# A change to a kernel

A Trainium2 kernel in Tile for eight cores. Each change is traced through the code before it is run; then its result is given, and at the end why.

## The inputs

From the reference program:

~~~python
kernel_name = 'mk_macaron_d1_jaxref_r4_291074'
~~~

The reference program's inputs, by name, type and shape, before any split over the cores:

~~~text
L0_attn_hidden_states: bfloat16 [2, 1024, 512]
L0_attn_W_in: bfloat16 [512, 4640]
L0_attn_b_in: bfloat16 [4640]
L0_attn_conv_w: bfloat16 [2560, 4]
L0_attn_conv_b: bfloat16 [2560]
L0_attn_A_log: bfloat16 [32]
L0_attn_D_param: bfloat16 [32]
L0_attn_dt_bias: bfloat16 [32]
L0_attn_norm_w: bfloat16 [2048]
L0_attn_W_out: bfloat16 [2048, 512]
L0_attn_b_out: bfloat16 [512]
L0_attn_mup_vector: bfloat16 [4640]
L0_ffn_gate_w: bfloat16 [8, 512]
L0_ffn_expert_w: bfloat16 [8, 512, 512]
L0_ffn_expert_b: bfloat16 [8, 512]
~~~

## The kernel

This version passes the check below.

~~~python
from concourse import bass, mybir
from concourse.libnrt import (
    PhysicalAddress,
    get_dma_mask_from_physical,
    logical_to_physical_core_id,
)
BF = mybir.dt.bfloat16
F32 = mybir.dt.float32
ACT = mybir.ActivationFunctionType
OP = mybir.AluOpType
EPS = 1e-5
E, D, H = 8, 512, 32
NZ, NX, NCH = 16, 20, 36
def input_shard_spec():
    return {"L0_attn_hidden_states": ("core_a", ("core_b", "hbm"), None)}
def _peer(arm, rank):
    logical = arm.logical - arm.logical % 8 + rank
    phys = logical_to_physical_core_id(logical, arm.node_id_4, trn_type="TRN2")
    return PhysicalAddress.from_phys(phys), get_dma_mask_from_physical(arm.pa.phys, phys)
def _mask_from(arm, rank):
    logical = arm.logical - arm.logical % 8 + rank
    phys = logical_to_physical_core_id(logical, arm.node_id_4, trn_type="TRN2")
    return get_dma_mask_from_physical(phys, arm.pa.phys)
def _bits(m):
    return bin(m).count("1")
def kernel(tc, ins, outs):
    with (
        tc.sbuf_pool(name="const", bufs=1) as cp,
        tc.sbuf_pool(name="big", bufs=1) as bp,
        tc.sbuf_pool(name="work", bufs=2) as wp,
        tc.psum_pool(name="ps", bufs=4) as pp,
    ):
        with tc.manual_schedule(engines={mybir.EngineType.PE}):
            _body(tc, ins, outs, cp, bp, wp, pp)
def _body(tc, ins, outs, cp, bp, wp, pp):
    nc = tc.nc
    out = outs[0]
    v, s, g, t = nc.vector, nc.scalar, nc.gpsimd, nc.tensor
    pid = nc.vector.partition_id()
    count = [0]
    def psum(shape, dt=F32, tag=None):
        if tag is None:
            tag = "my"[count[0] % 2]
            count[0] += 1
        return pp.tile(shape, dt, name="ps_" + tag, tag="ps_" + tag)
    q = nc.sync
    xin = cp.tile([128, 2, D], BF, name="xin")
    for c in range(2):
        q.dma_start(out=xin[:, c], in_=ins["L0_attn_hidden_states"][0, c * 128 : (c + 1) * 128])
    gw8 = cp.tile([8, D], BF, name="gw8")
    q.dma_start(out=gw8[:], in_=ins["L0_ffn_gate_w"][:, :])
    we = bp.tile([128, E, 4, D], BF, name="we")
    def load_expert(e):
        q.dma_start(out=we[:, e], in_=ins["L0_ffn_expert_w"][e].rearrange("(k p) o -> p k o", p=128))
    load_expert(0)
    load_expert(1)
    eb = cp.tile([8, D], BF, name="eb")
    q.dma_start(out=eb[:], in_=ins["L0_ffn_expert_b"][:, :])
    load_expert(2)
    load_expert(3)
    rows = cp.tile([128, 128], BF, name="rows")
    v.memset(rows[:], 0.0)
    ROW_B, ROW_M, ROW_CB, ROW_N = 0, 36, 72, 92
    q.dma_start(out=rows[0:36], in_=ins["L0_attn_b_in"][0:4608].rearrange("(r c) -> r c", c=128))
    q.dma_start(out=rows[36:72], in_=ins["L0_attn_mup_vector"][0:4608].rearrange("(r c) -> r c", c=128))
    q.dma_start(out=rows[72:92], in_=ins["L0_attn_conv_b"][:].rearrange("(r c) -> r c", c=128))
    q.dma_start(out=rows[92:108], in_=ins["L0_attn_norm_w"][:].rearrange("(r c) -> r c", c=128))
    cwr = cp.tile([NX, 128, 4], BF, name="cwr")
    q.dma_start(out=cwr[:], in_=ins["L0_attn_conv_w"][:, :].rearrange("(r c) k -> r c k", c=128))
    load_expert(4)
    load_expert(5)
    hb = cp.tile([128, 5, H], BF, name="hb")
    for i, src in enumerate(
        (
            ins["L0_attn_b_in"][4608:4640],
            ins["L0_attn_mup_vector"][4608:4640],
            ins["L0_attn_dt_bias"][:],
            ins["L0_attn_A_log"][:],
            ins["L0_attn_D_param"][:],
        )
    ):
        q.dma_start(out=hb[:, i], in_=src.partition_broadcast(128))
    load_expert(6)
    load_expert(7)
    w_in = ins["L0_attn_W_in"]
    wx = bp.tile([128, 4, 2592], BF, name="wx")
    for c0, c1 in ((2048, 2592), (0, 512), (512, 1024), (1024, 1536), (1536, 2048)):
        q.dma_start(out=wx[:, :, c0:c1], in_=w_in[:, 2048 + c0 : 2048 + c1].rearrange("(k p) c -> p k c", p=128))
    s.preload_act_table_set("natural_log_exp_and_others")
    gat = bp.tile([128, 7, 2, D], BF, name="gat")
    halo_in = cp.tile([3, D], BF, name="halo_in")
    st_in = bp.tile([128, 3, 512], BF, name="st_in")
    dec_in = cp.tile([128, 2, 8], F32, name="dec_in")
    ident = cp.tile([128, 128], BF, name="ident")
    g.memset(ident[:], 0.0)
    g.affine_select(ident[:], ident[:], [[-1, 128]], OP.not_equal, 1.0, base=0, channel_multiplier=1)
    onesb = cp.tile([128, 128], BF, name="onesb")
    g.memset(onesb[:], 1.0)
    epsc = cp.tile([128, 1], F32, name="epsc")
    g.memset(epsc[:], EPS)
    upper = cp.tile([128, 128], F32, name="upper")
    g.memset(upper[:], 1.0)
    g.affine_select(upper[:], upper[:], [[1, 128]], OP.is_ge, 0.0, base=0, channel_multiplier=-1)
    ones = cp.tile([128, 128], F32, name="ones")
    g.memset(ones[:], 1.0)
    causal = cp.tile([128, 128], BF, name="causal")
    g.memset(causal[:], 0.0)
    g.affine_select(causal[:], causal[:], [[1, 128]], OP.is_ge, -30000.0, base=0, channel_multiplier=-1)
    tri = cp.tile([128, 32], BF, name="tri")
    place = cp.tile([128, 224], BF, name="place")
    g.memset(place[:], 0.0)
    for i in range(4):
        P = slice(i * 32, i * 32 + 32)
        g.tensor_copy(tri[P], causal[P, P])
        g.tensor_copy(place[P, 96:128], ident[P, P])
    mean_w = cp.tile([128, 128], BF, name="mean_w")
    g.memset(mean_w[:], 1.0 / 256)
    sel = cp.tile([128, 4, 32], BF, name="sel")
    g.memset(sel[:], 1.0)
    g.affine_select(sel[:], sel[:], [[-32, 4], [0, 32]], OP.is_ge, 0.0, base=-28, channel_multiplier=1)
    g.affine_select(sel[:], sel[:], [[32, 4], [0, 32]], OP.is_ge, 0.0, base=31, channel_multiplier=-1)
    flags = cp.tile([128, 8, 4], F32, name="flags")
    g.memset(flags[:], 0.0)
    fv = flags[:].rearrange("p (b k) d -> p b k d", b=2)
    g.memset(fv[:, :, 1:, 0], 1.0)
    for d in range(1, 4):
        g.memset(fv[:, :, : 4 - d, d], 1.0)
    pre = bp.tile([128, 2, 560], BF, name="pre")
    g.memset(pre[:], 1.0)
    rpre = pre[:, :, 0:256].rearrange("p c (g s) -> p c g s", s=32)
    lpre = pre[:, :, 256:512].rearrange("p c (g s) -> p c g s", s=32)
    g.memset(lpre[:, :, :, 27:32], 0.0)
    g.memset(rpre[:, :, :, 24:27], -30000.0)
    g.memset(rpre[:, :, :, 27:28], 0.0)
    for r in range(1, 4):
        for pre_, sign in ((lpre, 1), (rpre, -1)):
            ap = pre_[:, :, :, 23 + r]
            g.affine_select(
                ap, ap, [[0, 2], [0, 8]], OP.is_ge, 0.0, base=-32 * r if sign > 0 else 32 * r - 1, channel_multiplier=sign
            )
    g.memset(gat[:], 0.0)
    cc_cm = tc.collective(
        replica_groups=[list(range(8))], shared_outs=[halo_in[:], st_in[:], gat[:], dec_in[:]], sems=7
    )
    cc = cc_cm.__enter__()
    idle = bp.tile([128, 512], BF, name="idle", tag="cfar")
    v.memset(idle[:], 0.0)
    pins = {"six": [], "silu": [], "late": []}
    stage = ["six"]
    def act6(*a, **k):
        i = s.activation(*a, **k)
        pins[stage[0]].append(i.ins)
        return i
    NOSYNC = mybir.DependencyInfo(mybir.DependencyClass.NoSync, mybir.DependencyReason.DATA)
    def table(name, earlier):
        load = s.preload_act_table_set(name)
        for i in earlier:
            tc.add_manual_dep(load.ins, i.name, NOSYNC, reason="table set")
        return load.ins
    def behind(load, ins_list):
        for i in ins_list:
            tc.add_manual_dep(i, load.name, NOSYNC, reason="table set")
    SYNC = mybir.DependencyInfo(mybir.DependencyClass.Sync, mybir.DependencyReason.DATA)
    normed, aggr, rstd, early, copied = [], [], [], [], []
    def layernorm(src, dst):
        with tc.high_priority():
            return _layernorm(src, dst)
    def centred(src, dst):
        with tc.high_priority():
            return _layernorm(src, dst, False)
    def _layernorm(src, dst, scaled=True):
        st = wp.tile([128, 6], F32, name="ln_st")
        i = v.bn_stats(st[:], src)
        if aggr:
            tc.add_manual_dep(i.ins, aggr[-1].ins.name, NOSYNC, reason="chunks in turn")
        mv = wp.tile([128, 2], F32, name="ln_mv")
        aggr.append(v.bn_aggr(mv[:], st[:]))
        if len(copied) == 1:
            tc.add_manual_dep(aggr[-1].ins, copied[0].ins.name, NOSYNC, reason="chunks in turn")
        if not scaled:
            aggr.append(v.tensor_scalar(dst, src, mv[:, 0:1], None, OP.subtract))
        ls = wp.tile([128, 1], F32, name="ln_ls")
        i = act6(ls[:], mv[:, 1:2], ACT.Ln, bias=epsc[:])
        for j in rstd[-1:] + (early if rstd else early[:1]):
            tc.add_manual_dep(i.ins, j.ins.name, NOSYNC, reason="chunks in turn")
        if rstd:
            early.clear()
        rs = wp.tile([128, 1], F32, name="ln_rs")
        rstd.append(act6(rs[:], ls[:], ACT.Exp, scale=-0.5))
        if scaled:
            normed.append(v.tensor_scalar(dst, src, mv[:, 0:1], rs[:], OP.subtract, OP.mult))
        return mv, rs
    def transpose4(dst, src, on_act=False):
        ps = psum([128, 4, 128], BF)
        for k in range(4):
            t.transpose(ps[:, k], src[:, k * 128 : (k + 1) * 128], ident[:])
        if on_act:
            early.append(act6(dst, ps[:], ACT.Copy))
        else:
            copied.append(v.tensor_copy(dst, ps[:]))
    def warm(n):
        for _ in range(n):
            ps = psum([128, 512])
            t.matmul(ps[:], idle[:, :128], idle[:], start=True, stop=True)
    class Moe:
        def __init__(self, c, src, first):
            self.c, self.src, self.first = c, src, first
            self.acc_in = src
            self.gx, self.gbc = gx[:, c], gbc[:, c]
            self.lt = None
        def raw(self):
            self.lt = wp.tile([128, 4, 128], BF, name="moe_lt", tag="bw")
            transpose4(self.lt[:], self.src, on_act=True)
        def inputs(self):
            xh = wp.tile([128, D], BF, name="moe_xh")
            self.mv, self.rs = centred(self.src, xh[:])
            self.hrs = wp.tile([128, 1], F32, name="moe_hrs")
            v.tensor_scalar(self.hrs[:], self.rs[:], 0.5, None, OP.mult)
            self.xh = xh
        def turn(self):
            self.xt = wp.tile([128, 4, 128], BF, name="moe_xt")
            with tc.high_priority():
                transpose4(self.xt[:], self.xh[:])
        def gates(self):
            with tc.high_priority():
                self._gates()
        def _gates(self):
            lt = self.lt or self.xt
            lg = psum([128, 8])
            for k in range(4):
                t.matmul(lg[:], lt[:, k], gwt[:, k], start=k == 0, stop=k == 3)
            if self.first:
                ls = wp.tile([128, 8], F32, name="moe_ls")
                nm = wp.tile([128, 1], F32, name="moe_nm")
                v.tensor_scalar(nm[:], self.mv[:, 0:1], -1.0, None, OP.mult)
                v.scalar_tensor_tensor(ls[:], sgw[:], nm[:], lg[:], OP.mult, OP.add)
            else:
                ls = lg
            top = wp.tile([128, 8], F32, name="moe_top")
            v.max(top[:], ls[:])
            neg = wp.tile([128, 1], F32, name="moe_neg")
            v.tensor_scalar(neg[:], top[:, 0:1], self.rs[:], -1.0, OP.mult, OP.mult)
            ex = wp.tile([128, 8], F32, name="moe_ex")
            act6(ex[:], ls[:], ACT.Exp, bias=neg[:], scale=self.rs[:])
            gt = wp.tile([128, 8], F32, name="moe_gt")
            sm = wp.tile([128, 1], F32, name="moe_sm")
            v.scalar_tensor_tensor(gt[:], ls[:], top[:, 1:2], ex[:], OP.is_ge, OP.mult, accum_out=sm[:])
            rc = wp.tile([128, 1], F32, name="moe_rc")
            v.reciprocal(rc[:], sm[:])
            self.gb = wp.tile([128, 2, 8], BF, name="moe_gb")
            v.tensor_scalar(self.gb[:, 1], gt[:], rc[:], self.hrs[:], OP.mult, OP.mult)
            self.last = v.tensor_scalar(self.gb[:, 0], gt[:], rc[:], 0.5, OP.mult, OP.mult)
            if self.first or self.c == 0:
                self.gt = wp.tile([128, 8], F32, name="moe_gf")
                v.tensor_scalar(self.gt[:], gt[:], rc[:], self.hrs[:], OP.mult, OP.mult)
        def rows(self):
            gp = psum([16, 128], BF)
            t.transpose(gp[:], self.gb[:].rearrange("p a e -> p (a e)"), ident[:])
            self.gtt = wp.tile([16, 128], BF, name="moe_gtt")
            act6(self.gtt[:], gp[:], ACT.Copy)
        def spread(self, es, pool=()):
            n = len(es)
            ps = psum([128, n, 128])
            for j, e in enumerate(es):
                t.matmul(ps[:, j], ident[:16, 8 + e : 9 + e].to_broadcast([16, 128]), self.gtt[:], start=True, stop=True)
            act6(self.gbc[:, es[0] : es[0] + n], ps[:], ACT.Copy)
            for e in es:
                (g if e in pool else v).tensor_tensor(
                    self.gx[:, e], self.xt[:], self.gbc[:, e].unsqueeze(1).to_broadcast([128, 4, 128]), OP.mult
                )
        def gated(self, es, cols=slice(0, D), dst=None, between=None):
            n = cols.stop - cols.start
            ps = psum([128, n])
            t.matmul(ps[:], self.gtt[:8], eb[:, cols], start=True, stop=False)
            for e in es:
                for k in range(4):
                    t.matmul(
                        ps[:], self.gx[:, e, k], we[:, e, k, cols], start=False, stop=e == es[-1] and k == 3,
                    )
                if between and e in between:
                    between[e]()
            v.tensor_tensor(xa[self.c][:, cols] if dst is None else dst, ps[:], self.acc_in[:, cols], OP.add)
        def expert(self, e, hold=False, mid=None):
            ps = psum([128, D])
            for k in range(4):
                t.matmul(ps[:], self.xt[:, k], we[:, e, k], start=k == 0, stop=k == 3)
                if mid and k == 1:
                    mid()
            def evacuate():
                self.evac = v.scalar_tensor_tensor(
                    xa[self.c][:], ps[:], self.gt[:, e : e + 1], self.acc_in, OP.mult, OP.add
                )
                self.acc_in = xa[self.c][:]
            if hold:
                return evacuate
            evacuate()
    xa = [bp.tile([128, D], F32, name="xa%d" % c) for c in range(2)]
    gx = bp.tile([128, 2, E, 4, 128], BF, name="gx", tag="ee")
    gbc = bp.tile([128, 2, E, 128], BF, name="gbc", tag="cdec")
    m1 = [Moe(c, xin[:, c], True) for c in range(2)]
    warm(4)
    gwt = cp.tile([128, 4, 8], BF, name="gwt")
    sgw = cp.tile([128, 8], F32, name="sgw")
    with tc.high_priority():
        m1[0].raw()
        m1[1].raw()
        ps = psum([128, 4, 8], BF)
        for k in range(4):
            t.transpose(ps[:, k], gw8[:, k * 128 : (k + 1) * 128], ident[:8, :8])
        early.append(act6(gwt[:], ps[:], ACT.Copy))
    m1[0].inputs()
    m1[0].turn()
    warm(1)
    with tc.high_priority():
        ps = psum([128, 8])
        for k in range(4):
            t.matmul(ps[:], onesb[:], gwt[:, k], start=k == 0, stop=k == 3)
        early.append(act6(sgw[:], ps[:], ACT.Copy))
    m1[0].gates()
    m1[1].inputs()
    m1[0].expert(0, mid=m1[1].turn)
    m1[1].gates()
    m1[1].expert(0)
    m1[0].expert(1)
    m1[1].expert(1)
    anchor = m1[1].evac.ins.name
    for m in m1:
        m.expert(2)
    m1[1].rows()
    m1[0].rows()
    m1[0].expert(3)
    m1[1].spread(range(4, 8))
    m1[1].expert(3)
    m1[0].spread(range(4, 8))
    def late(i):
        tc.add_manual_dep(i.ins, anchor, NOSYNC, reason="parameters wait")
    m1[1].gated(range(4, 8))
    ps = psum([128, 128], BF)
    t.transpose(ps[:], rows[:], ident[:])
    pv = cp.tile([128, 128], F32, name="pv")
    v.tensor_copy(pv[:], ps[:])
    cwk = cp.tile([NX, 4, 128], BF, name="cwk")
    late(v.tensor_copy(cwk[:], cwr[:].rearrange("r c k -> r k c")))
    ps = psum([128, 4, NX], BF)
    for k in range(4):
        t.transpose(ps[:, k], cwk[:, k], ident[:NX, :NX])
    cw = cp.tile([128, NX, 4], BF, name="cw")
    v.tensor_tensor(
        cw[:],
        ps[:].rearrange("p k r -> p r k"),
        pv[:, ROW_M + NZ : ROW_M + NCH].unsqueeze(2).to_broadcast([128, NX, 4]),
        OP.mult,
    )
    i32 = place[:, 96:128]
    dgb = bp.tile([128, 4, 4, 128], BF, name="dgb")
    for i in range(4):
        g.tensor_tensor(
            dgb[:, i],
            ident[:].unsqueeze(1).to_broadcast([128, 4, 128]),
            cw[:, 16 + i].unsqueeze(2).to_broadcast([128, 4, 128]),
            OP.mult,
        )
    dgx = bp.tile([128, 16, 4, 32], BF, name="dgx")
    for i in range(0, 16, 4):
        g.tensor_tensor(
            dgx[:, i : i + 4].rearrange("p a k c -> p (a k) c"),
            i32.unsqueeze(1).to_broadcast([128, 16, 32]),
            cw[:, i : i + 4].rearrange("p a k -> p (a k)").unsqueeze(2).to_broadcast([128, 16, 32]),
            OP.mult,
        )
    cws = cp.tile([128, NX], F32, name="cws")
    v.tensor_reduce(cws[:], cw[:], mybir.AxisListType.X, OP.add)
    cb = cp.tile([128, NX], F32, name="cb")
    v.tensor_tensor(cb[:], cws[:], pv[:, ROW_B + NZ : ROW_B + NCH], OP.mult)
    v.tensor_tensor(cb[:], cb[:], pv[:, ROW_CB : ROW_CB + NX], OP.add)
    cbx = cp.tile([128, 4, 4], F32, name="cbx")
    for a in range(4):
        for r in range(4):
            g.tensor_copy(
                cbx[a * 32 : a * 32 + 32, :, r].rearrange("p (f u) -> p f u", u=2),
                cb[r * 32 : r * 32 + 32, 0:16].rearrange("p (f a u) -> p f a u", f=2, u=2)[:, :, a],
            )
    zb = cp.tile([128, NZ], F32, name="zb")
    v.tensor_tensor(zb[:], pv[:, ROW_B : ROW_B + NZ], pv[:, ROW_M : ROW_M + NZ], OP.mult)
    vf = cp.tile([128, 4], F32, name="vf")
    late(v.tensor_copy(vf[:], flags[:, bass.ds(pid, 1), :].rearrange("p a d -> p (a d)")))
    vs = vf[:, 1:4]
    vm1 = cp.tile([128, 1], F32, name="vm1")
    v.tensor_scalar(vm1[:], vf[:, 0:1], -1.0, None, OP.add)
    hb0 = cp.tile([128, NX], F32, name="hb0")
    v.tensor_scalar(hb0[:, 0:4], pv[:, ROW_B + NZ + 16 : ROW_B + NCH], vm1[:], None, OP.mult)
    v.tensor_scalar(hb0[:, 4:20], pv[:, ROW_B + NZ : ROW_B + NZ + 16], vm1[:], None, OP.mult)
    bsum = cp.tile([128, 4], F32, name="bsum")
    late(v.tensor_reduce(bsum[:], ident[:].rearrange("p (b q) -> p q b", q=4), mybir.AxisListType.X, OP.add))
    bhi = cp.tile([128, 1], F32, name="bhi")
    late(
        v.tensor_reduce(
            bhi[:], ident[:].rearrange("p (b s) -> p b s", s=32)[:, :, 24:28], mybir.AxisListType.XY, OP.add
        )
    )
    v.tensor_scalar(bsum[:], bsum[:], bhi[:], None, OP.max)
    bmask = bp.tile([128, 4, 128], BF, name="bmask", tag="stAb")
    late(v.tensor_copy(bmask[:], bsum[:].unsqueeze(2).to_broadcast([128, 4, 128])))
    dtb = cp.tile([128, H], F32, name="dtb")
    late(v.tensor_tensor(dtb[:], hb[:, 0], hb[:, 1], OP.mult))
    v.tensor_tensor(dtb[:], dtb[:], hb[:, 2], OP.add)
    nega = cp.tile([128, H], F32, name="nega")
    act6(nega[:], hb[:, 3], ACT.Exp)
    v.tensor_scalar(nega[:], nega[:], -1.0, None, OP.mult)
    xt = bp.tile([128, 4, 262], BF, name="xt")
    XS = (slice(0, 128), slice(131, 259))
    xhs = []
    def norm_chunk(c):
        xh = wp.tile([128, D], BF, name="m_xh", tag="moe_xh")
        layernorm(xa[c][:], xh[:])
        xhs.append(xh)
    def hsmall(name):
        return bp.tile([128, 2, H], F32, name=name)
    lw, dt, dA, lnd, wexp = map(hsmall, ("lw", "dt", "dA", "lnd", "wexp"))
    u, au, ew = map(hsmall, ("u", "au", "ew"))
    cv = bp.tile([128, 2, 2, H], F32, name="cv")
    rem = bp.tile([128, 2, 2, H], F32, name="rem")
    rowsT = bp.tile([128, 2, 2, 2, 128], BF, name="rowsT")
    lT = rowsT[:, :, 0]
    rT = bp.tile([128, 2, 2, 4, 128], BF, name="rT", tag="rT")
    cdec = bp.tile([128, 2, 2, 4, 128], BF, name="cdec", tag="cdec")
    dec = bp.tile([128, 2, 8], F32, name="dec")
    ee = bp.tile([128, 2, 2, 4, 4, 128], BF, name="ee", tag="ee")
    def dt_of(c):
        with tc.high_priority():
            _dt_of(c)
    def _dt_of(c):
        dtp = psum([128, H])
        for k in range(4):
            t.matmul(dtp[:], xt[:, k, XS[c]], wx[:, k, 2560:2592], start=k == 0, stop=k == 3)
        v.tensor_tensor(u[:, c], dtp[:], hb[:, 1], OP.mult)
        v.tensor_tensor(u[:, c], u[:, c], dtb[:], OP.add)
        v.scalar_tensor_tensor(au[:, c], u[:, c], -1.0, u[:, c], OP.mult, OP.max)
        act6(au[:, c], au[:, c], ACT.Exp, scale=-1.0)
        v.tensor_scalar(ew[:, c], au[:, c], 1.0, None, OP.add)
        act6(lw[:, c], ew[:, c], ACT.Ln)
        v.scalar_tensor_tensor(au[:, c], ew[:, c], -1.0, au[:, c], OP.add, OP.subtract)
        v.tensor_tensor(lw[:, c], lw[:, c], au[:, c], OP.subtract)
        v.scalar_tensor_tensor(dt[:, c], u[:, c], 0.0, lw[:, c], OP.max, OP.add)
        v.tensor_tensor(dA[:, c], dt[:, c], nega[:], OP.mult)
        v.tensor_scalar(dA[:, c], dA[:, c], -88.0, None, OP.max)
        v.tensor_scalar(lnd[:, c], dt[:, c], 6e-20, None, OP.max)
        act6(lnd[:, c], lnd[:, c], ACT.Ln)
    def gq(ap):
        return ap.rearrange("p (g q) -> p g q", q=4)
    def cumsum(c):
        with tc.high_priority():
            _cumsum(c)
    def _cumsum(c):
        csp = psum([128, 2, H], tag="m")
        t.matmul(csp[:, 0], upper[:], dA[:, c], start=True, stop=True)
        t.matmul(csp[:, 1], ones[:], dA[:, c], start=True, stop=True)
        v.tensor_copy(cv[:, c, 0], csp[:, 0])
        v.tensor_tensor(cv[:, c, 1], lnd[:, c], csp[:, 0], OP.subtract)
        def part(i):
            return pre[:, c, i * 4 : i * 4 + 536].rearrange("p (w x) -> p w x", w=2)[:, :, 0:256].rearrange(
                "p w (g s) -> p w g s", s=32
            )[:, :, :, 0:4]
        full, left = (x[:, c].rearrange("p w (g q) -> p w g q", q=4) for x in (cv, rem))
        v.tensor_copy(part(0), full)
        v.tensor_tensor(left, full, part(0), OP.subtract)
        v.tensor_copy(part(1), left)
        v.tensor_tensor(left, left, part(1), OP.subtract)
        v.tensor_copy(part(2), left)
        act6(rpre[:, c, :, 28:32], gq(cv[:, c, 0]), ACT.Exp)
        v.tensor_tensor(wexp[:, c], cv[:, c, 1], csp[:, 1], OP.add)
        act6(wexp[:, c], wexp[:, c], ACT.Exp)
    turned = {}
    def turn_rows(c):
        with tc.high_priority():
            _turn_rows(c)
    def _turn_rows(c):
        ps = psum([128, 2, 2, 128], BF, tag="m")
        for hf in range(2):
            t.transpose(ps[:, 0, hf], lpre[:, c, hf * 4 : hf * 4 + 4].rearrange("p a b -> p (a b)"), ident[:])
            t.transpose(ps[:, 1, hf], rpre[:, c, hf * 4 : hf * 4 + 4].rearrange("p a b -> p (a b)"), ident[:])
        v.tensor_copy(rowsT[:, c], ps[:])
        for hf in range(2):
            turned[c] = v.tensor_tensor(
                rT[:, c, hf],
                rowsT[:, c, 1, hf].unsqueeze(1).to_broadcast([128, 4, 128]),
                bmask[:],
                OP.mult,
            )
    def scores(c, hf, tag="y"):
        dps = []
        for q4 in range(4):
            P = slice(q4 * 32, q4 * 32 + 32)
            dps.append(psum([128, 4, 128], tag=tag))
            t.matmul(dps[q4][:], lT[P, c, hf], rT[P, c, hf], start=True, stop=False, skip_group_check=True)
        for b in range(4):
            for q4 in range(4):
                P = slice(q4 * 32, q4 * 32 + 32)
                t.matmul(
                    dps[q4][:, :, b * 32 : b * 32 + 32], place[P, 96 - b * 32 : 224 - b * 32],
                    tri[P].unsqueeze(1).to_broadcast([32, 4, 32]),
                    start=False, stop=b == 3, skip_group_check=True,
                )
        for q4 in range(4):
            act6(ee[:, c, hf, q4], dps[q4][:], ACT.Exp)
    xb = bp.tile([128, NX, 259], BF, name="xb")
    order = [16, 17, 18, 19] + list(range(16))
    def wx_tile(i, k):
        return wx[:, k, order[i] * 128 : order[i] * 128 + 128]
    def proj_b(i, mid=None):
        ps = psum([128, 4, 128], tag="m")
        for j in range(4):
            for k in range(4):
                t.matmul(ps[:, j], wx_tile(i + j, k), xt[:, k, XS[1]], start=k == 0, stop=k == 3)
            if mid and j == 1:
                mid()
        act6(xb[:, i : i + 4, 131:259], ps[:], ACT.Copy)
    def proj_a(i, tag="m"):
        n = min(3, NX - i)
        ps = psum([128, 3, 131], tag=tag)
        for j in range(n):
            for k in range(4):
                t.matmul(ps[:, j], wx_tile(i + j, k), xt[:, k, 0:131], start=k == 0, stop=k == 3)
        if i < 6:
            act6(xb[:, i : i + n, 3:131], ps[:, :n, 0:128], ACT.Copy)
        else:
            v.tensor_copy(xb[:, i : i + n, 3:131], ps[:, :n, 0:128])
        v.scalar_tensor_tensor(
            xb[:, i : i + n, 0:3], ps[:, :n, 128:131], vf[:, 0:1],
            hb0[:, i : i + n].unsqueeze(2).to_broadcast([128, n, 3]), OP.mult, OP.add,
        )
    norm_chunk(1)
    wz = bp.tile([128, 4, 2048], BF, name="wz")
    for c0 in range(0, 2048, 512):
        i = q.dma_start(out=wz[:, :, c0 : c0 + 512], in_=w_in[:, c0 : c0 + 512].rearrange("(k p) c -> p k c", p=128))
        tc.add_manual_dep(i.ins, normed[-1].ins.name, SYNC, reason="the halo leaves first")
    wo = bp.tile([128, 16, D], BF, name="wo")
    wo_src = ins["L0_attn_W_out"][:, :].rearrange("(t p) o -> p t o", p=128)
    for i in range(0, 16, 8):
        q.dma_start(out=wo[:, i : i + 8], in_=wo_src[:, i : i + 8])
    bo = cp.tile([128, D], BF, name="bo")
    q.dma_start(out=bo[:], in_=ins["L0_attn_b_out"][:].partition_broadcast(128))
    for arm in tc.SwitchCoreId([mybir.EngineType.Pool], n=128):
        me = arm.logical % 8
        pa, mask = _peer(arm, me // 4 * 4 + (me + 1) % 4)
        cc.remote_dma(
            halo_in[:], xhs[0][125:128], remote_sem=cc.sems[0], pid=pa.pnc, routing_id=pa.rid, dma_engine_mask=mask
        )
        cc.wait_inc(
            cc.sems[0], _bits(_mask_from(arm, me // 4 * 4 + (me + 3) % 4)), acquire=[halo_in[:]], expected_ns=2500
        )
    dd = bp.tile([128, 2, 4, 32], BF, name="dd")
    for a in range(4):
        P = slice(a * 32, a * 32 + 32)
        for f in range(2):
            g.tensor_tensor(
                dd[P, f],
                i32[P].unsqueeze(1).to_broadcast([32, 4, 32]),
                hb[P, 4, f * 16 + a * 4 : f * 16 + a * 4 + 4].unsqueeze(2).to_broadcast([32, 4, 32]),
                OP.mult,
            )
    m1[0].gated(range(4, 8), between={6: lambda: transpose4(xt[:, :, XS[1]], xhs[0][:])})
    norm_chunk(0)
    dt_of(1)
    proj_b(0)
    proj_b(4)
    proj_b(8)
    transpose4(xt[:, :, XS[0]], xhs[1][:])
    proj_b(12, lambda: cumsum(1))
    hp = psum([128, 4, 4], BF, tag="m")
    for k in range(4):
        t.transpose(hp[:, k, 0:3], halo_in[:, k * 128 : (k + 1) * 128], ident[:3, :3])
    with tc.high_priority():
        v.tensor_copy(xt[:, :, 128:131], hp[:, :, 0:3])
    dt_of(0)
    proj_b(16)
    turn_rows(1)
    proj_a(0)
    proj_a(3)
    scores(1, 0)
    cumsum(0)
    proj_a(6)
    scores(1, 1)
    turn_rows(0)
    proj_a(9)
    proj_a(12)
    scores(0, 0)
    scores(0, 1, "m")
    proj_a(15, "y")
    proj_a(18, "y")
    to_silu = table("silu_and_others", pins["six"])
    stage[0] = "silu"
    ssd = bp.tile([128, 4 * 2592], BF, name="ssd", tag="wx")
    xtok = ssd[:, 0:4096].rearrange("p (c n) -> p c n", c=2)
    zs = ssd[:, 4096:8192].rearrange("p (c t i) -> p c t i", c=2, t=NZ)
    btok = ssd[:, 8192:8704].rearrange("p (c n) -> p c n", c=2)
    xs = bp.tile([128, NX, 256], BF, name="xs")
    def conv_bc(i):
        ps = psum([128, 2, 256])
        for j in range(2):
            for k in range(4):
                t.matmul(ps[:, j], dgb[:, i + j, k], xb[:, i + j, k : k + 256], start=k == 0, stop=k == 3)
        for j in range(2):
            act6(xs[:, 16 + i + j], ps[:, j], ACT.Silu, bias=cb[:, 16 + i + j : 17 + i + j])
    GR = [slice(i * 32, i * 32 + 32) for i in range(4)]
    def conv_quad(f, u, tag):
        ps = [psum([128, 256], tag=tag) for _ in range(4)]
        for k in range(4):
            for a in range(4):
                for r in range(4):
                    i = f * 8 + 2 * a + u
                    t.matmul(
                        ps[r][GR[a]], dgx[GR[r], i, k], xb[GR[r], 4 + i, k : k + 256],
                        start=k == 0, stop=k == 3, skip_group_check=True,
                    )
        for r in range(4):
            act6(xs[:, f * 8 + u * 4 + r], ps[r][:], ACT.Silu, bias=cbx[:, f * 2 + u, r : r + 1])
    def z_pair(i, tag=None):
        ps = psum([128, 2, 256], tag=tag)
        for j in range(2):
            for k in range(4):
                t.matmul(
                    ps[:, j].rearrange("p (c n) -> p c n", c=2), wz[:, k, (i + j) * 128 : (i + j + 1) * 128],
                    xt[:, k].rearrange("p (c n) -> p c n", c=2)[:, :, 0:128], start=k == 0, stop=k == 3,
                )
        for j in range(2):
            act6(
                zs[:, :, i + j], ps[:, j].rearrange("p (c n) -> p c n", c=2), ACT.Silu,
                scale=pv[:, ROW_M + i + j : ROW_M + i + j + 1], bias=zb[:, i + j : i + j + 1],
            )
    def tok_major(c, tiles, dst):
        ps = psum([128, len(tiles), 128], BF)
        for j, i in enumerate(tiles):
            t.transpose(ps[:, j], xs[:, i, c * 128 : c * 128 + 128], ident[:])
        v.tensor_copy(*(dst(ps) if callable(dst) else (dst, ps[:].rearrange("p a b -> p (a b)"))))
    gs = bp.tile([128, 4, 2, 2, 128], BF, name="gs", tag="dgb")
    def cross():
        gps = [psum([128, 2, 2, 128]) for _ in range(4)]
        for c in range(2):
            for hf in range(2):
                for q4 in range(4):
                    P = slice(q4 * 32, q4 * 32 + 32)
                    sl = slice(c * 128, c * 128 + 128)
                    t.matmul(gps[q4][:, c, hf], xs[P, 16 + hf, sl], xs[P, 18 + hf, sl], start=True, stop=True)
        for q4 in range(4):
            v.tensor_copy(gs[:, q4], gps[q4][:])
    def mix(c):
        return [
            v.tensor_tensor(
                ee[:, c, hf, q4], ee[:, c, hf, q4],
                gs[:, q4, c, hf].unsqueeze(1).to_broadcast([128, 4, 128]), OP.mult,
            )
            for hf in range(2)
            for q4 in range(4)
        ]
    def decays(c):
        for hf in range(2):
            cps = psum([128, 4, 128])
            t.matmul(cps[:], sel[:].rearrange("p a b -> p (a b)"), rT[:, c, hf], start=True, stop=True)
            v.tensor_copy(dec[:, c, hf * 4 : hf * 4 + 4], cps[:, :, 127])
            v.tensor_tensor(
                cdec[:, c, hf], xs[:, 18 + hf, c * 128 : c * 128 + 128].unsqueeze(1).to_broadcast([128, 4, 128]),
                cps[:], OP.mult,
            )
    def xtok_quad(f, u):
        for c in range(2):
            def views(ps):
                o = xtok[:, c, f * 1024 : f * 1024 + 1024].rearrange("p (a x) -> p a x", a=4)
                return (
                    o[:, :, u * 128 : u * 128 + 128].rearrange("p a (r i) -> p r a i", r=4),
                    ps[:].rearrange("p r (a i) -> p r a i", a=4),
                )
            tok_major(c, range(f * 8 + u * 4, f * 8 + u * 4 + 4), views)
    conv_bc(0)
    conv_bc(2)
    z_pair(0)
    conv_quad(0, 0, "m")
    conv_quad(0, 1, "y")
    for c in range(2):
        tok_major(c, (16, 17), btok[:, c])
    decays(1)
    xtok_quad(0, 0)
    conv_quad(1, 0, "m")
    decays(0)
    dsend = bp.tile([128, 8], F32, name="dsend")
    v.tensor_tensor(dsend[:], dec[:, 0], dec[:, 1], OP.mult)
    for arm in tc.SwitchCoreId([mybir.EngineType.Pool], n=128):
        me = arm.logical % 8
        total = 0
        for d in range(1, 3):
            pa, mask = _peer(arm, me // 4 * 4 + (me + 4 - d) % 4)
            cc.remote_dma(
                dec_in[:, d - 1], dsend[:], remote_sem=cc.sems[5], pid=pa.pnc, routing_id=pa.rid, dma_engine_mask=mask
            )
            total += _bits(_mask_from(arm, me // 4 * 4 + (me + d) % 4))
        cc.wait_inc(cc.sems[5], total, acquire=[dec_in[:]], expected_ns=2500)
    wst = bp.tile([128, 3, 8], F32, name="wst")
    v.tensor_scalar(wst[:, 1], dec_in[:, 0], vs[:, 1:2], None, OP.mult)
    v.tensor_scalar(wst[:, 2], dec_in[:, 0], vs[:, 2:3], None, OP.mult)
    v.tensor_tensor(wst[:, 2], wst[:, 2], dec_in[:, 1], OP.mult)
    xtok_quad(0, 1)
    conv_quad(1, 1, "y")
    cross()
    xtok_quad(1, 0)
    z_pair(2)
    xtok_quad(1, 1)
    z_pair(4, "y")
    def xh_tok(c, h):
        return xtok[:, c, h * 64 : h * 64 + 64]
    stAb = bp.tile([128, 8, 64], BF, name="stAb", tag="stAb")
    stsend = bp.tile([128, 3, 512], BF, name="stsend")
    sacc = bp.tile([128, 8, 64], F32, name="sacc")
    def b64(ap):
        return ap.unsqueeze(2).to_broadcast([128, 8, 64])
    bws = []
    for c in range(2):
        bw = wp.tile([128, 8, 4, 32], BF, name="bw")
        weighed = g.tensor_tensor(
            bw[:],
            btok[:, c].rearrange("p (g s) -> p g s", s=32).unsqueeze(2).to_broadcast([128, 8, 4, 32]),
            gq(wexp[:, c]).unsqueeze(3).to_broadcast([128, 8, 4, 32]),
            OP.mult,
        )
        bws.append(bw)
    def state(c):
        ps = psum([128, 8, 64])
        for h in range(H):
            hf, q4, q_ = h // 16, h // 4 % 4, h % 4
            t.matmul(
                ps[q4 * 32 : q4 * 32 + 32, hf * 4 + q_], bws[c][:, h // 4, q_], xh_tok(c, h),
                start=h // 4 < 4 and q_ == 0, stop=True, skip_group_check=True,
            )
        return ps
    sp = [state(0), state(1)]
    with tc.high_priority():
        v.tensor_tensor(sacc[:], sp[0][:], b64(dec[:, 1]), OP.mult)
        v.tensor_tensor(sacc[:], sacc[:], sp[1][:], OP.add)
        act6(stsend[:, 0].rearrange("p (a b) -> p a b", a=8), sacc[:], ACT.Copy, scale=vs[:, 0:1])
        sent = v.tensor_tensor(stsend[:, 1].rearrange("p (a b) -> p a b", a=8), sacc[:], b64(wst[:, 1]), OP.mult)
        g.tensor_tensor(stsend[:, 2].rearrange("p (a b) -> p a b", a=8), sacc[:], b64(wst[:, 2]), OP.mult)
        act6(stAb[:], sp[0][:], ACT.Copy)
    for arm in tc.SwitchCoreId([mybir.EngineType.Pool], n=128):
        me = arm.logical % 8
        total = 0
        for d in range(1, 4):
            pa, mask = _peer(arm, me // 4 * 4 + (me + d) % 4)
            cc.remote_dma(
                st_in[:, d - 1], stsend[:, d - 1], remote_sem=cc.sems[1],
                pid=pa.pnc, routing_id=pa.rid, dma_engine_mask=mask,
            )
            total += _bits(_mask_from(arm, me // 4 * 4 + (me + 4 - d) % 4))
        cc.wait_inc(cc.sems[1], total, acquire=[st_in[:]], expected_ns=3500)
    for i in mix(0):
        tc.add_manual_dep(i.ins, sent.ins.name, NOSYNC, reason="the states leave first")
    cfar = bp.tile([128, 2, 4, 128], BF, name="cfar", tag="cfar")
    far = g.tensor_tensor(
        cfar[:].rearrange("p f q i -> p (f q) i"), cdec[:, 1].rearrange("p f q i -> p (f q) i"),
        dec[:, 0].unsqueeze(2).to_broadcast([128, 8, 128]), OP.mult,
    )
    tc.add_manual_dep(far.ins, weighed.ins.name, NOSYNC, reason="the states first")
    for i in range(6, NZ - 2, 2):
        z_pair(i, "y" if i == 6 else "m")
    def y_out(ys, h):
        hf, q4, q_ = h // 16, h // 4 % 4, h % 4
        return ys[q4][(q_ % 2) * 64 : (q_ % 2) * 64 + 64, hf * 2 + q_ // 2]
    def direct(c, ys):
        sl = slice(c * 128, (c + 1) * 128)
        for hf in range(2):
            for u in range(2):
                for r in range(4):
                    for q4 in range(4):
                        t.matmul(
                            ys[q4][GR[r], hf * 2 + u], dd[GR[q4], hf, 2 * u + r // 2],
                            xs[GR[q4], hf * 8 + u * 4 + r, sl],
                            start=hf == 0 and u == 0, stop=False, skip_group_check=True,
                        )
    def intra(c, ys):
        for q4 in range(4):
            for hf in range(2):
                for q_ in range(4):
                    h = hf * 16 + q4 * 4 + q_
                    t.matmul(
                        y_out(ys, h), xh_tok(c, h), ee[:, c, hf, q4, q_], start=False, stop=False,
                        skip_group_check=True,
                    )
    hsum = bp.tile([128, 2, 512], BF, name="hsum", tag="rT")
    hin = hsum[:, 1].rearrange("p (h n) -> p h n", h=8)
    def inter(c, ys):
        terms = [(hin, cfar if c else cdec[:, 0])]
        if c:
            terms.insert(0, (stAb, cdec[:, 1]))
        for state_, dec_ in terms:
            for hf in range(2):
                for q_ in range(4):
                    for q4 in range(4):
                        P = slice(q4 * 32, q4 * 32 + 32)
                        t.matmul(
                            y_out(ys, hf * 16 + q4 * 4 + q_), state_[P, hf * 4 + q_], dec_[P, hf, q_],
                            start=False, stop=True, skip_group_check=True,
                        )
    yb = bp.tile([128, 2, NZ, 128], BF, name="yb", tag="xb")
    yn = bp.tile([128, 2, NZ, 128], BF, name="yn", tag="dgx")
    def pick(ap, q4):
        return ap.rearrange("p (f r) i -> p f r i", f=2)[:, :, q4 * 2 : q4 * 2 + 2]
    made = {}
    def in_turn(*keys):
        for a, b in zip(keys, keys[1:]):
            tc.add_manual_dep(made[b], made[a].name, NOSYNC, reason="pieces in turn")
    def gate(c, ys, q4):
        made["gate", c, q4] = v.tensor_tensor(
            pick(yb[:, c], q4), ys[q4][:].rearrange("p (f r) i -> p f r i", f=2), pick(zs[:, c], q4), OP.mult
        ).ins
    sqs = {}
    def square(c, q4):
        sqs[c, q4] = sq = wp.tile([128, 2, 2, 128], BF, name="sq", tag="moe_xt")
        if q4 == 0 or q4 == 3 - c:
            made["sq", c, q4] = act6(sq[:], pick(yb[:, c], q4), ACT.Square).ins
        else:
            made["sq", c, q4] = (g if c else v).tensor_tensor(
                sq[:], pick(yb[:, c], q4), pick(yb[:, c], q4), OP.mult
            ).ins
    def rms(c, q4):
        sq = sqs[c, q4]
        ps = psum([128, 2, 128], tag="y")
        for r in range(2):
            t.matmul(ps[:], mean_w[:], sq[:, :, r], start=r == 0, stop=r == 1)
        made["ln", c, q4] = act6(ps[:], ps[:], ACT.Ln, bias=epsc[:]).ins
        rb = wp.tile([128, 2, 128], BF, name="rms_r", tag="moe_xh")
        made["exp", c, q4] = act6(rb[:], ps[:], ACT.Exp, scale=-0.5).ins
        made["yn", c, q4] = v.tensor_tensor(
            pick(yn[:, c], q4), pick(yb[:, c], q4), rb[:].unsqueeze(2).to_broadcast([128, 2, 2, 128]), OP.mult
        ).ins
    def out_proj(c, ps, q4):
        for i in (q4 * 2, q4 * 2 + 1, 8 + q4 * 2, 9 + q4 * 2):
            t.matmul(ps[:], yn[:, c, i], wo[:, i], start=i == 0, stop=i == 15)
        if q4 == 3:
            v.tensor_tensor(xa[c][:], ps[:], xa[c][:], OP.add)
    ysA = [psum([128, 4, 128], tag="y") for _ in range(4)]
    direct(0, ysA)
    z_pair(NZ - 2, "m")
    to_exp = table("natural_log_exp_and_others", pins["silu"])
    stage[0] = "late"
    for c in range(2):
        g.tensor_tensor(xa[c][:], xa[c][:], bo[:], OP.add)
    intra(0, ysA)
    with tc.high_priority():
        v.tensor_tensor(hsum[:, 0], st_in[:, 0], st_in[:, 1], OP.add)
        v.tensor_tensor(hsum[:, 1], hsum[:, 0], st_in[:, 2], OP.add)
    for i in mix(1):
        tc.add_manual_dep(i.ins, sent.ins.name, NOSYNC, reason="the states leave first")
    for i in range(16):
        if i < 10:
            x = v.tensor_scalar(wo[:, i], wo[:, i], pv[:, ROW_N + i : ROW_N + i + 1], None, OP.mult)
            tc.add_manual_dep(x.ins, turned[0].ins.name, NOSYNC, reason="the decays first")
        else:
            g.tensor_scalar(wo[:, i], wo[:, i], pv[:, ROW_N + i : ROW_N + i + 1], None, OP.mult)
    ysB = [psum([128, 4, 128], tag="m") for _ in range(4)]
    direct(1, ysB)
    inter(0, ysA)
    with tc.high_priority():
        gate(0, ysA, 0)
        square(0, 0)
        gate(0, ysA, 1)
        square(0, 1)
        gate(0, ysA, 2)
        square(0, 2)
    intra(1, ysB)
    with tc.high_priority():
        rms(0, 0)
        gate(0, ysA, 3)
        square(0, 3)
    inter(1, ysB)
    with tc.high_priority():
        rms(0, 1)
    rms(0, 2)
    po = [psum([128, D], tag="y"), None]
    out_proj(0, po[0], 0)
    gate(1, ysB, 0)
    square(1, 0)
    gate(1, ysB, 1)
    square(1, 1)
    out_proj(0, po[0], 1)
    rms(0, 3)
    gate(1, ysB, 2)
    square(1, 2)
    rms(1, 0)
    out_proj(0, po[0], 2)
    gate(1, ysB, 3)
    square(1, 3)
    rms(1, 1)
    out_proj(0, po[0], 3)
    rms(1, 2)
    po[1] = psum([128, D], tag="m")
    out_proj(1, po[1], 0)
    rms(1, 3)
    out_proj(1, po[1], 1)
    in_turn(("gate", 0, 0), ("gate", 0, 1), ("sq", 0, 1), ("gate", 0, 2), ("sq", 0, 2), ("yn", 0, 0), ("gate", 0, 3),
            ("yn", 0, 1), ("gate", 1, 0), ("yn", 0, 2), ("gate", 1, 1), ("yn", 0, 3), ("gate", 1, 2), ("yn", 1, 0),
            ("gate", 1, 3))
    in_turn(("sq", 0, 0), ("ln", 0, 0), ("exp", 0, 0), ("ln", 0, 1), ("exp", 0, 1), ("ln", 0, 2), ("exp", 0, 2),
            ("sq", 0, 3), ("sq", 1, 0), ("ln", 0, 3), ("exp", 0, 3), ("ln", 1, 0), ("exp", 1, 0))
    gx = bp.tile([128, 2, E, 4, 128], BF, name="gx2", tag="ee")
    gbc = bp.tile([128, 2, E, 128], BF, name="gbc2", tag="cdec")
    m2 = [Moe(c, xa[c][:], False) for c in range(2)]
    m2[0].inputs()
    out_proj(1, po[1], 2)
    m2[0].turn()
    out_proj(1, po[1], 3)
    m2[0].gates()
    m2[1].inputs()
    for e in range(2):
        m2[0].expert(e)
    held = [m2[0].expert(2, True)]
    m2[1].turn()
    m2[0].rows()
    held.append(m2[0].expert(3, True))
    m2[1].gates()
    with tc.high_priority():
        m2[0].spread(range(5, 8), pool=(6, 7))
    held.append(m2[0].expert(4, True))
    for evacuate in held:
        evacuate()
        tc.add_manual_dep(m2[0].evac.ins, m2[1].last.ins.name, NOSYNC, reason="gates first")
    ob = bp.tile([128, 2, D], BF, name="ob", tag="xt")
    of = out[:, :, :].rearrange("b s d -> (b s) d").rearrange("(r c p) d -> p r c d", c=2, p=128)
    def gather(c, cols, sem):
        for arm in tc.SwitchCoreId([mybir.EngineType.Pool], n=128):
            me = arm.logical % 8
            if me:
                pa, mask = _peer(arm, 0)
                cc.remote_dma(
                    gat[:, me - 1, c, cols], ob[:, c, cols], remote_sem=sem,
                    pid=pa.pnc, routing_id=pa.rid, dma_engine_mask=mask,
                )
            else:
                cc.wait_inc(
                    sem, sum(_bits(_mask_from(arm, r)) for r in range(1, 8)), acquire=[gat[:, :, c, cols]],
                    expected_ns=2500,
                )
    def store(c, cols):
        nc.sync.dma_start(out=of[:, 0, c, cols], in_=ob[:, c, cols])
        nc.sync.dma_start(out=of[:, 1:8, c, cols], in_=gat[:, :, c, cols])
    m2[0].gated(
        range(5, 8), dst=ob[:, 0],
        between={5: m2[1].rows, 6: lambda: m2[1].spread(range(4)), 7: lambda: m2[1].spread(range(4, 8))},
    )
    gather(0, slice(0, D), cc.sems[2])
    store(0, slice(0, D))
    for sem, cols, ready in (
        (3, slice(0, 256), slice(0, 256)), (4, slice(256, 384), None), (6, slice(384, 512), slice(256, 512)),
    ):
        m2[1].gated(range(8), cols, ob[:, 1, cols])
        gather(1, cols, cc.sems[sem])
        if ready:
            store(1, ready)
    behind(to_silu, pins["silu"])
    behind(to_exp, pins["late"])
    cc_cm.__exit__(None, None, None)
~~~

## The check

Each version is built for the chip and then run in the instruction-level simulator with its race detector on. The run must end, and the outputs must be finite and agree with the reference within bounds. A version can fail by a data race, a semaphore race, a deadlock, NaN or inf, wrong values, a read of memory that it has not written, or a refusal by the build. The simulator fills memory that was never written with NaN and refuses most reads of bytes that still belong to an earlier tile. Tile gives a tile its slot at its first write; tiles of one tag take their slots in the order in which the code first writes them, while other ready work may be reordered; a deadlock over slots is found when the kernel is built.

## Change 1, to the kernel above

~~~diff
--- before.py
+++ after.py
@@ -37,8 +37,9 @@
     out = outs[0]
     v, s, g, t = nc.vector, nc.scalar, nc.gpsimd, nc.tensor
     pid = nc.vector.partition_id()
-    count = [0]
+    count, only = [0], [None]
     def psum(shape, dt=F32, tag=None):
+        tag = tag or only[0]
         if tag is None:
             tag = "my"[count[0] % 2]
             count[0] += 1
@@ -603,7 +604,7 @@
         for j in range(2):
             act6(xs[:, 16 + i + j], ps[:, j], ACT.Silu, bias=cb[:, 16 + i + j : 17 + i + j])
     GR = [slice(i * 32, i * 32 + 32) for i in range(4)]
-    def conv_quad(f, u, tag):
+    def conv_quad(f, u, tag, raw=False):
         ps = [psum([128, 256], tag=tag) for _ in range(4)]
         for k in range(4):
             for a in range(4):
@@ -613,8 +614,15 @@
                         ps[r][GR[a]], dgx[GR[r], i, k], xb[GR[r], 4 + i, k : k + 256],
                         start=k == 0, stop=k == 3, skip_group_check=True,
                     )
+        out_, bias = xs[:, f * 8 + u * 4 : f * 8 + u * 4 + 4], cbx[:, f * 2 + u]
         for r in range(4):
-            act6(xs[:, f * 8 + u * 4 + r], ps[r][:], ACT.Silu, bias=cbx[:, f * 2 + u, r : r + 1])
+            if raw:
+                with tc.high_priority():
+                    v.tensor_scalar(out_[:, r], ps[r][:], bias[:, r : r + 1], None, OP.add)
+            else:
+                act6(out_[:, r], ps[r][:], ACT.Silu, bias=bias[:, r : r + 1])
+        if raw:
+            act6(out_, out_, ACT.Silu)
     def z_pair(i, tag=None):
         ps = psum([128, 2, 256], tag=tag)
         for j in range(2):
@@ -671,16 +679,17 @@
                     ps[:].rearrange("p r (a i) -> p r a i", a=4),
                 )
             tok_major(c, range(f * 8 + u * 4, f * 8 + u * 4 + 4), views)
+    only[0] = "y"
+    conv_quad(0, 0, "y", raw=True)
+    conv_quad(0, 1, "m", raw=True)
     conv_bc(0)
     conv_bc(2)
-    z_pair(0)
-    conv_quad(0, 0, "m")
-    conv_quad(0, 1, "y")
+    xtok_quad(0, 0)
+    conv_quad(1, 0, "m")
     for c in range(2):
         tok_major(c, (16, 17), btok[:, c])
     decays(1)
-    xtok_quad(0, 0)
-    conv_quad(1, 0, "m")
+    xtok_quad(0, 1)
     decays(0)
     dsend = bp.tile([128, 8], F32, name="dsend")
     v.tensor_tensor(dsend[:], dec[:, 0], dec[:, 1], OP.mult)
@@ -698,13 +707,11 @@
     v.tensor_scalar(wst[:, 1], dec_in[:, 0], vs[:, 1:2], None, OP.mult)
     v.tensor_scalar(wst[:, 2], dec_in[:, 0], vs[:, 2:3], None, OP.mult)
     v.tensor_tensor(wst[:, 2], wst[:, 2], dec_in[:, 1], OP.mult)
-    xtok_quad(0, 1)
-    conv_quad(1, 1, "y")
-    cross()
+    conv_quad(1, 1, "m")
     xtok_quad(1, 0)
-    z_pair(2)
+    z_pair(0)
     xtok_quad(1, 1)
-    z_pair(4, "y")
+    only[0] = None
     def xh_tok(c, h):
         return xtok[:, c, h * 64 : h * 64 + 64]
     stAb = bp.tile([128, 8, 64], BF, name="stAb", tag="stAb")
@@ -750,6 +757,7 @@
             )
             total += _bits(_mask_from(arm, me // 4 * 4 + (me + 4 - d) % 4))
         cc.wait_inc(cc.sems[1], total, acquire=[st_in[:]], expected_ns=3500)
+    cross()
     for i in mix(0):
         tc.add_manual_dep(i.ins, sent.ins.name, NOSYNC, reason="the states leave first")
     cfar = bp.tile([128, 2, 4, 128], BF, name="cfar", tag="cfar")
@@ -758,8 +766,8 @@
         dec[:, 0].unsqueeze(2).to_broadcast([128, 8, 128]), OP.mult,
     )
     tc.add_manual_dep(far.ins, weighed.ins.name, NOSYNC, reason="the states first")
-    for i in range(6, NZ - 2, 2):
-        z_pair(i, "y" if i == 6 else "m")
+    for i in range(2, NZ - 2, 2):
+        z_pair(i, "y" if i <= 6 else "m")
     def y_out(ys, h):
         hf, q4, q_ = h // 16, h // 4 % 4, h % 4
         return ys[q4][(q_ % 2) * 64 : (q_ % 2) * 64 + 64, hf * 2 + q_ // 2]
@@ -853,7 +861,9 @@
             x = v.tensor_scalar(wo[:, i], wo[:, i], pv[:, ROW_N + i : ROW_N + i + 1], None, OP.mult)
             tc.add_manual_dep(x.ins, turned[0].ins.name, NOSYNC, reason="the decays first")
         else:
-            g.tensor_scalar(wo[:, i], wo[:, i], pv[:, ROW_N + i : ROW_N + i + 1], None, OP.mult)
+            x = g.tensor_scalar(wo[:, i], wo[:, i], pv[:, ROW_N + i : ROW_N + i + 1], None, OP.mult)
+            if i > 12:
+                tc.add_manual_dep(x.ins, far.ins.name, NOSYNC, reason="the states first")
     ysB = [psum([128, 4, 128], tag="m") for _ in range(4)]
     direct(1, ysB)
     inter(0, ysA)
~~~

### Trace

1. The diff, hunk by hunk.
 - `psum`: `only` added; an untagged call takes `only[0]` before the alternating "m"/"y".
 - `conv_quad`: a `raw` form; DVE adds the bias from PSUM into `xs`, then one in-place Silu runs over four `xs` tiles.
 - Region order: both f=0 quads come first, raw, tags "y" and "m"; `conv_bc` and all untagged tiles go to "y"; `z_pair(0)` moves behind `xtok_quad(1, 0)`; `conv_quad(1, 1)` goes to "m".
 - `only[0] = None` before `state`.
 - `cross()` moves behind the state send.
 - The z loop becomes `range(2, NZ - 2, 2)`, tag "y" up to 6.
 - `wo` scaling on Pool for i > 12 gets a NoSync edge from `far`.

2. Shapes and operand rules of the raw form. `out_ = xs[:, f*8+u*4 : +4]` is [128,4,256]; `bias = cbx[:, f*2+u]` is [128,4], and `bias[:, r:r+1]` is [128,1] F32. DVE reads one PSUM tensor and writes bf16 to SBUF; the Trainium skill's PSUM page permits a VectorE read of PSUM and restricts narrow dtypes only for writes into PSUM, so the operand is legal. The (f,u) pairs (0,0), (0,1), (1,0), (1,1) give tiles 0-3, 4-7, 8-11, 12-15: the same indices as before.

3. Does the in-place Silu race with a reader or run before the adds? It reads the four slices that the four DVE adds write, so Tile records RAW edges. Readers such as `tok_major`'s `t.transpose(ps[:, j], xs[:, i, ...])` come later in code and depend on the Silu's write. Input and output patterns are identical, element for element, so no shifted overlap arises. `cbx` is written in full earlier: a in 0..3 covers the partitions, r in 0..3 the last index, and f,u the middle four.

4. Values of the raw form. Formerly silu(ps + bias) ran on fp32; now ps + bias is rounded to bf16 first. That is a relative error of about 2^-9 on the argument, similar to the rounding of the bf16 `xs` that follows. Quads (1,0) and (1,1) keep the fp32 route. A gross deviation does not follow from this.

5. Activation tables. At these calls `stage[0]` is "silu", so the in-place Silus land in `pins["silu"]` and `behind(to_silu, pins["silu"])` places them after the load. The raw evacuations are DVE work and need no table. `to_exp` takes `pins["silu"]` as predecessors; its list is built after `z_pair(NZ - 2, "m")`, hence it includes the new Silus and the moved z pairs.

6. Does PE's fixed order deadlock on slots? Each tag has 4 slots. Entry: "y" last held `scores(0,0)` and `proj_a(15)`, `proj_a(18)`; "m" held `scores(0,1,"m")`; these are emptied by ACT Exp or DVE copies that depend on earlier PE work only. `conv_quad(0,0,"y")` fills 4 y slots, freed by four DVE adds. `conv_quad(0,1,"m")` fills 4 m slots, also freed by adds. `conv_bc(0)`, `conv_bc(2)` take two y slots, freed by Silu. `xtok_quad(0,0)` takes two y, needing only quad (0,0)'s Silu. `conv_quad(1,0,"m")` reuses m after the adds.

7. Middle and last trips. Two `tok_major` tiles, two from `decays(1)`, two from `xtok_quad(0,1)`, two from `decays(0)` run through y; each has DVE evacuations whose other inputs are already issued (`rT`, `xs` 18 and 19 from `conv_bc(2)`). `conv_quad(1,1,"m")` waits for the Silus of (1,0). `xtok_quad(1,0)`, `z_pair(0)` and `xtok_quad(1,1)` again use y, one to two tiles at a time. No holder waits on a later matmul, so this part contains no cycle.

8. Does the alternating count shift under the later held MoE tiles? Old untagged calls in the region: conv_bc 2, z_pair(0) and z_pair(2) 2, btok 2, decays 4, xtok quads 8, cross 4: 22, even. New calls in the region do not count: 0, even. So `state` starts on the same parity. `cross` then adds 4 before the MoE, even once more. The `held` experts' tiles therefore meet the same tags as in the passing version.

9. State and cross. `sp` occupies one m and one y. `cross` needs two of each: 3 in each tag, under 4. `sp[0]` is released by the DVE multiply and the ACT copy into `stAb`, `sp[1]` by the DVE add; their inputs are `dec[:, 1]` and `sacc`, ready from `decays`. Later `z_pair` tiles may wait for these, but the release does not depend on z. Each `gps[q4]` receives one row tile only and is 2*2*128*4 = 2048 bytes, one bank.

10. Is `gs` read before it is written? `cross()` stands before `for i in mix(0)`, so the `v.tensor_copy(gs[:, q4], ...)` precede the reads of `gs[:, q4, c, hf]`. `gs` shares tag "dgb"; its slot comes free after `conv_bc(2)`, earlier on PE. `sent` depends on `dec_in` and `sacc`, not on `gs`, so the NoSync edge from `sent` to `mix(0)` closes no loop.

11. `ssd`, tag "wx". The first write was z's Silu; now it is `xtok`'s DVE copy. The slot waits for the last `proj_a` matmul, which PE issued before any quad. `xtok`, `zs`, `btok` occupy 0:4096, 4096:8192, 8192:8704, disjoint.

12. z coverage. `z_pair(0)`, then 2,4,...,12, then 14: sixteen tiles, all before `gate` reads `zs`. y takes 2,4,6 and m takes 8,10,12,14; their Silus drain before `ysA` and `ysB` need four slots each. `direct(0, ysA)` is issued before z 14, but that uses m and does not need ysA freed.

13. Pool edges. `far` precedes the `wo` scalings in code and depends on `cdec`, `dec`, `weighed` and the old `idle` slot; none needs `wo` 13 to 15. Both ends are on Pool, so NoSync suffices for order, and `out_proj` still has Tile's own dependency on `wo`.

14. Remote waits. `dsend` depends on both `decays`, whose PE work precedes nothing that waits on `dec_in`. `bw` on Pool may follow that wait, and `state` waits for `bw`; every core sends before it waits, so symmetry leaves no cross-core cycle. Semaphore counts and `acquire` lists are untouched.

15. Forecast: the riskiest new access is the in-place Silu over DVE-written `xs`, closed by `act6(out_, out_, ACT.Silu)` standing after the four adds on the same tracked tile. Next is the slot order with most tiles forced to "y", closed by steps 6 to 9. The remaining doubt is scheduling of DVE under high priority, and the extra bf16 rounding. A pass is expected.

Verdict before the run: it passes the check (chance of passing: 88 in 100).

### Result

The version passed the check.

## Why change 1 passed

A near version read memory that it had not written, or went out of bounds:

~~~text
concourse.bass_interp.WorkerFailure: Worker process crashed during simulation: 3 (exit code 1), 4 (exit code 1)
Worker 3 raised RuntimeError: Attempt to read data for sbuf tensor gs_1236 (id: 125) accessed memory that's potentially conflicting with
- dgb_448 (line 356, id: 78)
(The other workers' errors are in this exception's `raised`, and on stderr.)
~~~

From that version to this one:

~~~diff
--- before.py
+++ after.py
@@ -758,4 +758,5 @@
             total += _bits(_mask_from(arm, me // 4 * 4 + (me + 4 - d) % 4))
         cc.wait_inc(cc.sems[1], total, acquire=[st_in[:]], expected_ns=3500)
+    cross()
     for i in mix(0):
         tc.add_manual_dep(i.ins, sent.ins.name, NOSYNC, reason="the states leave first")
@@ -766,5 +767,4 @@
     )
     tc.add_manual_dep(far.ins, weighed.ins.name, NOSYNC, reason="the states first")
-    cross()
     for i in range(2, NZ - 2, 2):
         z_pair(i, "y" if i <= 6 else "m")
~~~

The easiest place to break is `gs`, which shares tag "dgb" with the convolution weights. `gs[:, q4]` is first written by `v.tensor_copy(gs[:, q4], gps[q4][:])` inside `cross()`, and the eight multiplies of `mix(0)` read `gs[:, q4, c, hf]`. The change moves `cross()` from behind `conv_quad(1, 1)` to behind the state send. It stays right because `cross()` still stands before `for i in mix(0):`. Those reads therefore depend on the copies, and the copies take the slot after the last `conv_bc` matmul has read `dgb`.

The near version has `cross()` after the `far` edge, so `mix(0)` is traced while `gs` has no write and no slot. Its message names the pair: a read of `gs_1236` on memory potentially conflicting with `dgb_448`. The two lines that differ are the moved `cross()`. The deciding rule, from the stated check and the message, is that a tile gets its slot at its first write and most reads of bytes that still belong to an earlier tile are refused.

The other risks close too. Each raw Silu follows its four adds on the same slices. `sp` and `gps` together take three slots per tag, of four. Every send precedes any read of the slice it sends into. The passing kernel has `cross()` earlier still.

On a chip. No chip run of this version is shown, and a pass in the simulator leaves that open.

The trace in hindsight. The forecast was right. Step 10 decided it: `cross()` stands before `mix(0)`, so the `gs` copies precede the reads; the near run shows exactly what the opposite order gives. Step 14 is false in "`bw` on Pool may follow that wait": `cc.wait_inc(cc.sems[5], ...)` executes nothing and holds no engine, so Pool has no wait there. Later accesses of `dec_in` wait, here the `wst` operations on DVE. The same step's "whose PE work precedes nothing that waits on `dec_in`" has the order backwards: `decays` stands before the `wst` products that read `dec_in` and before everything they feed, and what the argument needs is that `decays` and the PE work ahead of it wait for nothing that `dec_in` feeds, which holds. Its conclusion of no cross-core cycle stands. The recounts hold: 22 old untagged tiles, three slots per tag with `cross`, 2048 bytes per `gps` tile, sixteen z tiles. The pass settles the doubts over bf16 rounding in the raw quads and over DVE priority, for the simulator's inputs.

To carry over. When a producer helper moves later in a kernel whose tile shares a tag with an older tile, check that its first write still stands in the code before every reader, including readers hidden in a helper's list such as `mix`.
